# A change to a kernel

A Trainium2 kernel in raw Bass. Each change is traced through the code before it is run; then its result is given, and at the end why.

## The inputs

From the reference program:

~~~python
kernel_name = 'mk_prb_d1_jaxref_r4_5be171'
~~~

The reference program's inputs, by name, type and shape:

~~~text
L0_attn_x: float32 [8, 512, 256]
L0_attn_WQ: float32 [256, 256]
L0_attn_WK: float32 [256, 256]
L0_attn_WV: float32 [256, 256]
L0_attn_WO: float32 [256, 256]
L0_ffn_Wq: float32 [16, 256, 64]
L0_ffn_Wk: float32 [16, 256, 64]
L0_ffn_Wv: float32 [16, 8, 256, 64]
L0_ffn_Wo: float32 [16, 8, 64, 256]
L0_ffn_Wsel_v: float32 [16, 8, 256]
L0_ffn_Wsel_o: float32 [16, 8, 256]
L0_ffn_ln1_g: float32 [256]
L0_ffn_ln1_b: float32 [256]
L0_ffn_ln2_g: float32 [256]
L0_ffn_ln2_b: float32 [256]
L0_ffn_W1: float32 [256, 1024]
L0_ffn_b1: float32 [1024]
L0_ffn_W2: float32 [1024, 256]
L0_ffn_b2: float32 [256]
~~~

## The kernel

This version passes the check below. Parts that the changes do not touch are left out, as marked.

~~~python
from contextlib import ExitStack
import concourse.bass as bass
from concourse import mybir
B, S, D = 8, 512, 256
H = 16
CA = D // H
P, E = 64, 8
F = 1024
NROT = 32
HALF = NROT // 2
EPS = 1e-5
NP = 128
TT = S // NP
KC = D // NP
FC = F // NP
HP = H // 2
NQK = 4 * P
NA = 6 * CA
NG = 4 * E
NPROJ = NQK + NA + NG
STK = 6 * CA
STRIP = 2 * CA
BIG = 1e30
SIG_ONE = 17.4
PAIRS = B * HP
SLOTS = 8
UNITS = 2 * SLOTS
PRO, FIRST, INNER, LAST, TAIL = range(5)
BEHIND = ("R", "AT", "AC", "ON", "U", "UH", "UL", "J", "YA")
AHEAD = ("P", "V", "QK", "ST", "QH", "QL", "SO", "RP", "RS", "PA", "PB", "VN", "SQ", "SK", "EX", "CH")
PE_FILL = [[("R", 0), ("AT", 0), ("P", 0)],
           [("AC", 0), ("P", 1), ("P", 2), ("P", 3)],
           [("J", 0), ("J", 1)],
           [("J", 2), ("J", 3), ("V", 0)],
           [("V", 1), ("J", 4), ("V", 2)],
           [("V", 3), ("J", 5), ("V", 4)],
           [("QK", 0), ("QK", 1), ("J", 6), ("V", 5)],
           [("V", 6), ("J", 7), ("ST", 0), ("ST", 1), ("V", 7)]]
ACT_FILL = [[("AT", 0), ("UH", 0), ("P", 0)],
            [("AC", 0), ("UH", 1), ("P", 1), ("P", 2), ("P", 3), ("EX", 0)],
            [("UH", 2), ("UH", 3)],
            [("UH", 4)],
            [("UH", 5)],
            [("UH", 6)],
            [("QH", 0), ("QH", 1), ("UH", 7)],
            [("SO", 0), ("SO", 1)]]
DVE_FILL = [[("ON", 0), ("U", 0), ("U", 1)],
            [("U", 2)],
            [("CH", 0), ("U", 3)],
            [("CH", 1), ("U", 4)],
            [("V", 0), ("V", 1), ("U", 5)],
            [("V", 2), ("U", 6), ("V", 3)],
            [("RECIP", 0), ("V", 4), ("QL", 0), ("QL", 1), ("U", 7)],
            [("V", 5), ("V", 6), ("YA", 0), ("V", 7)]]
POOL_FILL = [[("VC", 0), ("UL", 0)],
             [("VA", 0), ("UL", 1)],
             [("RP", 0), ("UL", 2), ("UL", 3)],
             [("RS", 0), ("UL", 4), ("PA", 0)],
             [("UL", 5), ("PB", 0), ("VN", 0)],
             [("UL", 6), ("SQ", 0)],
             [("SK", 0), ("UL", 7), ("RD", 0)],
             []]
V_ORDER = [(0, 0), (0, 1), (1, 0), (1, 1), (0, 2), (0, 3), (1, 2), (1, 3)]
def present(kind, job):
    if job[0] in BEHIND:
        return kind in (INNER, LAST, TAIL)
    if job[0] in AHEAD:
        return kind in (PRO, FIRST, INNER)
    return kind in (FIRST, INNER, LAST)
def fill(kind, table, s):
    return [j for j in table[s] if present(kind, j)]
def fills(kind, table):
    jobs = [j for s in range(SLOTS) for j in fill(kind, table, s)]
    return sorted(jobs, key=lambda j: j[0] in ("QK", "ST", "QH", "QL", "SO")) if kind == PRO else jobs
W_JOBS = {k: [j for j in fills(k, PE_FILL) if j[0] in ("AT", "AC", "P", "V", "QK")] for k in range(5)}
NW = len(W_JOBS[INNER])
W_BASE = {PRO: 0, FIRST: len(W_JOBS[PRO]), INNER: len(W_JOBS[PRO]) + len(W_JOBS[FIRST]) - NW}
W_BASE[LAST] = W_BASE[INNER]
W_BASE[TAIL] = W_BASE[LAST] + len(W_JOBS[LAST])
def w_at(kind, it, job):
    i = W_BASE[kind] + W_JOBS[kind].index(job)
    return i % 2, it * (NW // 2) + i // 2, it * NW + i
def t_jobs(kind, bank):
    out = []
    for s in range(SLOTS):
        for j in fill(kind, PE_FILL, s):
            if (j[0] == "R" and bank == 0) or j == ("ST", bank):
                out.append(j)
        if kind in (FIRST, INNER, LAST):
            out.append(("turn", s))
    return out
T_JOBS = {(k, i): t_jobs(k, i) for k in range(5) for i in range(2)}
NT = [len(T_JOBS[INNER, i]) for i in range(2)]
T_BASE = {}
for i in range(2):
    T_BASE[PRO, i] = 0
    T_BASE[FIRST, i] = len(T_JOBS[PRO, i])
    T_BASE[INNER, i] = T_BASE[LAST, i] = T_BASE[FIRST, i] + len(T_JOBS[FIRST, i]) - NT[i]
    T_BASE[TAIL, i] = T_BASE[LAST, i] + len(T_JOBS[LAST, i])
def t_at(kind, it, bank, job):
    return it * NT[bank] + T_BASE[kind, bank] + T_JOBS[kind, bank].index(job)
def build(nc, x, wqk, wv, wo, w_out, w1, w2, b1, rows, ident, ident_h, mask, rope, rank, out):
    f32, bf16, f32r = mybir.dt.float32, mybir.dt.bfloat16, mybir.dt.float32r
    ALU, ACT, AX = mybir.AluOpType, mybir.ActivationFunctionType, mybir.AxisListType
    x_v = x.rearrange("b (t p) d -> b p t d", p=NP)
    out_v = out.rearrange("b (t p) d -> b p t d", p=NP)
    xs_d = nc.dram_tensor("xs_d", (B, 2, NP, S * KC), f32).ap()
    go_d = nc.dram_tensor("go_d", (PAIRS, 2, E, S), f32).ap()
    a_d = nc.dram_tensor("a_d", (B, 2, HP, 2, STRIP, S), f32).ap()
    rden_d = nc.dram_tensor("rden_d", (B, H, S), f32).ap()
    with ExitStack() as ctx:
        def sb(name, shape, dt=f32):
            return ctx.enter_context(nc.sbuf_tensor(name, shape, dt))
        def sem(name):
            return ctx.enter_context(nc.semaphore(name))
        ident_sb = sb("ident_sb", [NP, NP])
        ident_hb = sb("ident_hb", [NP, NP], bf16)
        mask_sb = sb("mask_sb", [NP, NP], bf16)
        rope_sb = sb("rope_sb", [NP, 2, TT, HALF])
        rank_sb = sb("rank_sb", [NP, E])
        b1_sb = sb("b1_sb", [NP, FC])
        zero_hb = sb("zero_hb", [NP, S], bf16)
        primer = sb("primer", [1, 8])
        wq_st = sb("wq_st", [NP, KC * NPROJ])
        st = sb("st", [NP, 2, 2 * S])
        wq_h = sb("wq_h", [NP, KC, NPROJ], f32r)
        wq_l = sb("wq_l", [NP, KC, NPROJ], f32r)
        wv_h = sb("wv_h", [NP, 2, KC, S], f32r)
        wv_l = sb("wv_l", [NP, 2, KC, S], f32r)
        wo_h = sb("wo_h", [NP, E, D], f32r)
        wo_l = sb("wo_l", [NP, E, D], f32r)
        xx = sb("xx", [NP, 2, 2, KC, S // 2], f32r)
        y_sb = sb("y_sb", [NP, B, KC, S])
        gv = sb("gv", [NP, TT, 2, E])
        go_rows = sb("go_rows", [NP, TT * 2 * E])
        go_turned = sb("go_turned", [NP, TT * 2 * E])
        go = sb("go", [NP, E, S])
        raw = sb("raw", [NP, TT, NPROJ])
        rot = sb("rot", [NP, 4, TT, 4, HALF])
        part = sb("part", [NP, 4, TT, 3, CA], bf16)
        stack = sb("stack", [NP, 4, TT, 6, CA], bf16)
        stackT = sb("stackT", [STK, 4, S], bf16)
        q_h = sb("q_h", [NP, S], f32r)
        q_l = sb("q_l", [NP, S], f32r)
        k_h = sb("k_h", [NP, S], f32r)
        k_l = sb("k_l", [NP, S], f32r)
        vm = sb("vm", [NP, 2, S])
        v_next = sb("v_next", [NP, TT, 2, P])
        v_sb = sb("v_sb", [NP, TT, 2, P])
        va_next = sb("va_next", [NP, TT, 2, CA])
        va = sb("va", [NP, TT, 2, STRIP])
        nmax = sb("nmax", [NP, UNITS])
        den = sb("den", [NP, TT, 2])
        rden = sb("rden", [NP, TT, 2])
        rden_w = sb("rden_w", [NP, TT, 2, P])
        probs = sb("probs", [NP, 2, 2, S])
        pt_e = sb("pt_e", [NP, 2, TT, S])
        pt_c = sb("pt_c", [NP, 2, TT, S])
        oo = sb("oo", [NP, 2, S])
        uf = sb("uf", [NP, 2, S])
        u_h = sb("u_h", [NP, 2, S], f32r)
        u_l = sb("u_l", [NP, 2, S], f32r)
        a_out = sb("a_out", [4 * STRIP, S])
        stats = sb("stats", [NP, TT, 6])
        mv = sb("mv", [NP, TT, 2])
        var = sb("var", [NP, TT])
        root = sb("root", [NP, TT])
        rstd = sb("rstd", [NP, TT])
        best = sb("best", [NP, TT * 4])
        rest = rot[:, 0].rearrange("q t g c -> q g t c")
        pe8 = pt_e[:].rearrange("q j t s -> q (j t) s")
        pc8 = pt_c[:].rearrange("q j t s -> q (j t) s")
        def rows_view(ap):
            return ap.rearrange("q a (c n) -> q (a c) n", n=D)
        x_sb = [rows_view(pc8[:, 2 * i:2 * i + 2]) for i in range(2)]
        xn = [rows_view(pc8[:, 4 + 2 * i:6 + 2 * i]) for i in range(2)]
        x_high = [(q_h[:], k_h[:]), (u_h[:, 0], u_h[:, 1])]
        x_low = [(q_l[:], k_l[:]), (u_l[:, 0], u_l[:, 1])]
        level, one, two, odds = (vm[:, i // 2, i % 2 * (S // 2):i % 2 * (S // 2) + TT * NG].rearrange("q (t n) -> q t n", t=TT) for i in range(4))
        w1_sb = go[:, 0:4].rearrange("q (k a) s -> q k (a s)", k=KC)
        w2_sb = go[:, 4:8].rearrange("q a (c n) -> q (a c) n", n=D)
        hT = pe8
        x_c = x_sb
        s1 = [rows_view(probs[:, 0]), rows_view(pc8[:, 4:6])]
        s1T = probs[:, 1]
        acc = rows_view(pc8[:, 6:8])
        aT = uf
        aT_late = rot[:].rearrange("q a t g c -> q (a t g c)").rearrange("q (k s) -> q k s", k=KC)
        rden_b = oo
        rows_sb = raw[:].rearrange("q t n -> q (t n)")[:, 0:5 * D].rearrange("q (r n) -> q r n", n=D)
        w_out_sb = vm[:, 0].rearrange("q (k n) -> q k n", k=KC)
        fin = st[:, 0].rearrange("q (t n) -> q t n", t=TT)
        den_all, rden_all = st[:, 1].rearrange("q (g s) -> q g s", g=2), st[:, 0, 0:S]
        bank = [ctx.enter_context(nc.psum_tensor(f"bank{i}", [NP, S], f32)) for i in range(8)]
        ybank = bank[0:2]
        sbank = bank[2:4]
        tbank = bank[4:6]
        wbank = bank[6:8]
        consts_in = sem("consts_in")
        zeroed = sem("zeroed")
        xa_in = [sem("xa_in0"), sem("xa_in1")]
        wq_in = sem("wq_in")
        st_in = [sem("st_in0"), sem("st_in1")]
        wsplit_step = sem("wsplit_step")
        wq_split = sem("wq_split")
        wv_split = [sem("wv_split0"), sem("wv_split1")]
        wo_split = [sem("wo_split0"), sem("wo_split1")]
        norm_step = sem("norm_step")
        xn_ready = sem("xn_ready")
        var_ready = sem("var_ready")
        root_ready = sem("root_ready")
        a_full = [sem(f"a_full{i}") for i in range(4)]
        a_free = [sem(f"a_free{i}") for i in range(4)]
        a_step = sem("a_step")
        xh_ready = sem("xh_ready")
        xl_ready = sem("xl_ready")
        xs_out = [sem("xs_out0"), sem("xs_out1")]
        x_in = [sem("x_in0"), sem("x_in1")]
        odds_ready = sem("odds_ready")
        choose_step = sem("choose_step")
        go_ready = sem("go_ready")
        go_stored = sem("go_stored")
        go_in = [sem("go_in0"), sem("go_in1")]
        w_full = sem("w_full")
        w_free = [sem("w_free0"), sem("w_free1")]
        t_full = [sem("t_full0"), sem("t_full1")]
        t_free = [sem("t_free0"), sem("t_free1")]
        s_full = sem("s_full")
        nmax_ready = sem("nmax_ready")
        exp_done = sem("exp_done")
        qk_high = sem("qk_high")
        rope_ready = sem("rope_ready")
        stack_ready = sem("stack_ready")
        pool_step = sem("pool_step")
        v_ready = sem("v_ready")
        vc_ready = sem("vc_ready")
        rden_ready = sem("rden_ready")
        rden_wide = sem("rden_wide")
        u_ready = sem("u_ready")
        uh_done = sem("uh_done")
        ul_done = sem("ul_done")
        o_done = sem("o_done")
        y_free = sem("y_free")
        a_stored = sem("a_stored")
        den_in = sem("den_in")
        rden_made = sem("rden_made")
        rden_out = sem("rden_out")
        c_in = sem("c_in")
        xc_in = [sem("xc_in0"), sem("xc_in1")]
        aT_in = sem("aT_in")
        aT_ready = sem("aT_ready")
        c_full = {n: sem("c_full_" + n) for n in ("w0", "w1", "y0", "y1", "f0", "f1", "z0", "z1")}
        c_free = {n: sem("c_free_" + n) for n in ("w0", "w1", "y0", "y1", "f0", "f1", "z0", "z1")}
        s1_ready = sem("s1_ready")
        acc_ready = sem("acc_ready")
        resid_ready = sem("resid_ready")
        fin_step = sem("fin_step")
        fin_ready = sem("fin_ready")
# ... lines 259 to 261 left out
        def s1T_at(b):
            return max(0, 2 * b - 1)
        def wo_at(b):
            return 2 * b + 2 if b < B - 1 else 2 * b + 1
        block = ctx.enter_context(nc.Block())
        @block.sync
        def _(sp):
# ... lines 269 to 271 left out
            def load_wq(p):
                sp.dma_start(wq_st[:], wqk[bass.ds(p, 1)].rearrange("o q c -> (o q) c")).then_inc(wq_in, 16)
            def load_wv(p, j):
                sp.dma_start(st[:, j], wv[bass.ds(p, 1), :, j].rearrange("o q c -> (o q) c")).then_inc(st_in[j], 16)
            def load_wo(p, j):
                sp.dma_start(st[:, j], wo[bass.ds(p, 1), :, j].rearrange("o q c -> (o q) c")).then_inc(st_in[j], 16)
            def load_x_rows(b):
                sp.dma_start(x_sb[b % 2], x_v[b]).then_inc(xa_in[b % 2], 16)
# ... lines 280 to 299 left out
            def load_x(b, half):
                sp.dma_start(xx.bitcast(f32)[:, half].rearrange("q l k c -> q (l k c)"), xs_d[bass.ds(b, 1), half].rearrange("o q c -> (o q) c")).then_inc(x_in[half], 16)
            def store_go(n):
                sp.wait_ge(go_ready, n + 1)
                for a in range(4):
                    sp.dma_start(go_d[bass.ds(n, 1)].rearrange("o j e (u v a c) -> (o v) (j e) u a c", u=2, v=2, a=4)[:, :, :, a, :],
                                 go_turned[a * 32:(a + 1) * 32, :].rearrange("q (u c) -> q u c", u=2)).then_inc(go_stored, 16)
            def load_go(n, half):
                es = slice(half * E // 2, (half + 1) * E // 2)
                sp.wait_ge(go_stored, n * 64 + 64)
                for j in range(2):
                    sp.dma_start(go[j * P:(j + 1) * P, es, :], go_d[bass.ds(n, 1), j, es, :].to_broadcast([P, E // 2, S])).then_inc(go_in[half], 16)
            def store_a(p, b, kind, it):
                at, prior, _ = w_at(kind, it, ("AC", 0))
                sp.wait_ge(w_free[at], prior + 1)
                for g in range(2):
                    sp.dma_start(a_d[bass.ds(b, 1), g, bass.ds(p, 1)].rearrange("o r j c s -> (o r j c) s"), a_out[2 * g * STRIP:2 * (g + 1) * STRIP, :]).then_inc(a_stored, 16)
            def v_full(kind, it, i):
                sp.wait_ge(w_full, w_at(kind, it, ("V", i))[2] + 1)
# ... lines 319 to 350 left out
            def middle(p):
                with sp.Fori(1, B - 2) as b:
                    body(p, b, INNER, before=(p, b - 1), after=(p, b + 2))
            def ends(p):
                body(p, B - 2, INNER, before=(p, B - 3), after=(p + 1, 0), weights=True)
                body(p, B - 1, INNER, before=(p, B - 2), after=(p + 1, 1), more=True)
# ... lines 357 to 383 left out
            def load_aT(b):
                for k in range(KC):
                    for g in range(2):
                        sp.dma_start((aT, aT_late)[g][:, k], a_d[b, g, k * HP // 2:(k + 1) * HP // 2, :, 0:CA, :].rearrange("p j c s -> (p j) c s")).then_inc(aT_in, 16)
                    sp.dma_start(rden_b[:, k], rden_d[b, k * HP:(k + 1) * HP].unsqueeze(1).to_broadcast([HP, CA, S])).then_inc(aT_in, 16)
# ... lines 389 to 405 left out
        def _(pool):
# ... lines 407 to 411 left out
            def halves(high, low, src, zeros, step, done):
                nc.gpsimd.tensor_tensor(high, src, zeros, ALU.add).then_inc(wsplit_step, 1)
                pool.wait_ge(wsplit_step, step)
                nc.gpsimd.tensor_tensor(low, src, high.bitcast(f32), ALU.subtract).then_inc(done, 1)
            def split_wq(p):
                pool.wait_ge(wq_in, 16 * p + 16)
                halves(wq_h[:], wq_l[:], wq_st[:].rearrange("q (k n) -> q k n", k=KC),
                       zero_hb[:, None, 0:NPROJ].to_broadcast([NP, KC, NPROJ]), 5 * p + 1, wq_split)
            def split_wv(p, j):
                pool.wait_ge(st_in[j], 32 * p + 16)
                halves(wv_h[:, j], wv_l[:, j], st[:, j].rearrange("q (k n) -> q k n", k=KC),
                       zero_hb[:, None, :].to_broadcast([NP, KC, S]), 5 * p + 2 + j, wv_split[j])
            def split_wo(p, j):
                pool.wait_ge(st_in[j], 32 * p + 32)
                es = slice(j * E // 2, (j + 1) * E // 2)
                halves(wo_h[:, es].rearrange("q (a e) d -> q a (e d)", a=2), wo_l[:, es].rearrange("q (a e) d -> q a (e d)", a=2),
                       st[:, j].rearrange("q (a n) -> q a n", a=2),
                       zero_hb[:, None, :].to_broadcast([NP, 2, S]), 5 * p + 4 + j, wo_split[j])
            def split_x(b):
                for k in range(KC):
                    pool.wait_ge(xh_ready, KC * b + k + 1)
                    low = nc.gpsimd.tensor_tensor(x_low[b % 2][k], y_sb[:, b, k], x_high[b % 2][k].bitcast(f32), ALU.subtract)
                low.then_inc(xl_ready, 1)
# ... lines 435 to 440 left out
            def body(kind, it, p=None, wv_next=False, wo_now=False):
                n = it + 1 if kind != PRO else 0
                def step(k):
                    pool.wait_ge(pool_step, n * 5 + k)
                def proj_done():
                    for t in (TT - 2, TT - 1):
                        at, prior, _ = w_at(kind, it, ("P", t))
                        pool.wait_ge(w_free[at], prior + 1)
# ... lines 449 to 456 left out
                def do(job):
                    name, e = job
                    if name == "VC":
                        if kind != FIRST:
                            pool.wait_ge(w_full, w_at(kind, it, ("AT", 0))[2] + 1)
                        pool.wait_ge(v_ready, it * 8 + 8)
                        nc.gpsimd.tensor_tensor(v_sb[:].rearrange("q t j c -> q (t j c)"), v_next[:].rearrange("q t j c -> q (t j c)"), zero_hb[:], ALU.add).then_inc(vc_ready, 1)
                    elif name == "VA":
                        if kind != FIRST:
                            pool.wait_ge(w_full, w_at(kind, it, ("AC", 0))[2] + 1)
                        pool.wait_ge(stack_ready, it + 1)
                        nc.gpsimd.tensor_tensor(va[:, :, :, 0:CA], va_next[:], zero_hb[:, 0:TT * 2 * CA].rearrange("q (t j c) -> q t j c", t=TT, j=2), ALU.add).then_inc(vc_ready, 1)
                    elif name == "UL":
                        of = it - 1 if kind != TAIL else it
                        pool.wait_ge(uh_done, of * E + e + 1)
# ... lines 472 to 478 left out
                    elif name == "RP":
# ... lines 480 to 485 left out
                        nc.gpsimd.tensor_tensor(rot[:, 3], c, cos, ALU.mult).then_inc(pool_step, 1)
                    elif name == "RS":
                        step(1)
                        nc.gpsimd.tensor_tensor(a, rot[:, 0], rot[:, 1], ALU.subtract)
                        nc.gpsimd.tensor_tensor(c, rot[:, 2], rot[:, 3], ALU.add).then_inc(rope_ready, 1)
                    elif name == "PA":
                        nc.gpsimd.tensor_tensor(part[:, :, :, 0, :], src, zeros, ALU.add).then_inc(pool_step, 1)
                        step(2)
# ... lines 494 to 557 left out
        def _(pe):
            pe.wait_ge(consts_in, 6 * 16)
            pe.wait_ge(zeroed, 3)
            def turn_in(b):
                pe.wait_ge(xn_ready, b + 1)
                for k in range(KC):
                    i = b % 2 * KC + k
                    if b > 1:
                        pe.wait_ge(a_free[i], b // 2)
                    for t in range(TT):
                        mm = nc.tensor.transpose(bank[i][:, t * NP:(t + 1) * NP], xn[b % 2][:, t, k * NP:(k + 1) * NP], ident_sb[:])
                    mm.then_inc(a_full[i], 1)
# ... lines 570 to 573 left out
            def three(out, chunks):
                n = 0
                for lh, ll, rh, rl in chunks:
                    for lhs, rhs in ((lh, rh), (lh, rl), (ll, rh)):
                        n += 1
                        last = nc.tensor.matmul(out, lhs, rhs, start=n == 1, stop=n == 3 * len(chunks))
                return last
# ... lines 581 to 596 left out
            def body(kind, it):
                n = it + 1 if kind != PRO else 0
                of = it if kind == TAIL else it - 1
                def w_bank(job):
                    at, prior, _ = w_at(kind, it, job)
                    if kind != PRO or W_JOBS[PRO].index(job) > 1:
                        pe.wait_ge(w_free[at], prior)
                    return wbank[at]
                def t_bank(i, job):
                    if kind != PRO:
                        pe.wait_ge(t_free[i], t_at(kind, it, i, job))
                    return tbank[i]
                def turn(s):
                    for j in range(2):
                        o = t_bank(j, ("turn", s))
                        pe.wait_ge(exp_done, it * UNITS + 2 * s + j + 1)
                        for c in range(TT if s % 2 == 0 else s // 2 + 1):
                            mm = nc.tensor.transpose(o[:, c * NP:(c + 1) * NP], probs[:, s % 2, j, c * NP:(c + 1) * NP], ident_sb[:])
                        mm.then_inc(t_full[j], 1)
                def project(t):
                    o = w_bank(("P", t))
                    if t == 0:
                        pe.wait_ge(wq_split, (n >> 3) + 1)
                    if t % 2 == 0:
                        pe.wait_ge(x_in[t // 2], 16 * n + 16)
                    c = slice(t % 2 * NP, (t % 2 + 1) * NP)
                    three(o[:, 0:NPROJ], [(xx[:, t // 2, 0, k, c], xx[:, t // 2, 1, k, c], wq_h[:, k], wq_l[:, k]) for k in range(KC)]).then_inc(w_full, 1)
                def values(i):
                    j, t = V_ORDER[i]
                    o = w_bank(("V", i))
                    if i in (0, 2):
                        pe.wait_ge(wv_split[j], (n >> 3) + 1)
                    c = slice(t % 2 * NP, (t % 2 + 1) * NP)
                    three(o[:], [(xx[:, t // 2, 0, k, c], xx[:, t // 2, 1, k, c], wv_h[:, j, k], wv_l[:, j, k]) for k in range(KC)]).then_inc(w_full, 1)
                def turn_heads(i):
                    o = w_bank(("QK", i))
                    pe.wait_ge(rope_ready, n + 1)
                    for t in range(TT):
                        mm = nc.tensor.transpose(o[:, t * NP:(t + 1) * NP], raw[:, t, i * NP:(i + 1) * NP], ident_sb[:])
                    mm.then_inc(w_full, 1)
                def turn_stack(i):
                    o = t_bank(i, ("ST", i))
                    pe.wait_ge(stack_ready, n + 1)
                    for g in range(2):
                        for t in range(TT):
                            mm = nc.tensor.transpose(o.bitcast(bf16)[0:STK, (g * TT + t) * NP:(g * TT + t + 1) * NP],
                                                     stack[:, 2 * i + g, t].rearrange("q s c -> q (s c)"), ident_hb[:])
                    mm.then_inc(t_full[i], 1)
                def turn_rden():
                    o = t_bank(0, ("R", 0))
                    pe.wait_ge(rden_wide, of + 1)
                    for t in range(TT):
                        mm = nc.tensor.transpose(o[:, t * NP:(t + 1) * NP], rden_w[:, t].rearrange("q j c -> q (j c)"), ident_sb[:])
                    mm.then_inc(t_full[0], 1)
                def turned_before(s):
                    for i in range(2):
                        if kind == TAIL:
                            pe.wait_ge(t_free[i], t_at(LAST, it, i, ("turn", s)) + 1)
                        else:
                            pe.wait_ge(t_free[i], t_at(INNER, it, i, ("turn", s)) + 1 - NT[i])
                def attend():
                    o = w_bank(("AT", 0))
                    pe.wait_ge(vc_ready, 2 * of + 1)
                    turned_before(6)
                    for k in range(TT):
                        for j in range(2):
                            mm = nc.tensor.matmul(o[j * P:(j + 1) * P, :], v_sb[:, k, j, :], pt_e[:, j, k, :], start=k == 0, stop=k == TT - 1)
                    mm.then_inc(w_full, 1)
                def attend_causal():
                    o = w_bank(("AC", 0))
                    pe.wait_ge(vc_ready, 2 * of + 2)
                    turned_before(7)
                    for ks in ((0, 1), (3, 2)):
                        for g, k in enumerate(ks):
                            for j in range(2):
                                c = slice((2 * g + j) * STRIP, (2 * g + j + 1) * STRIP)
                                mm = nc.tensor.matmul(o[c, k * NP:S], va[:, k, j, :], pt_c[:, j, k, k * NP:S], start=k < 2, stop=k > 1, skip_group_check=True)
                    mm.then_inc(w_full, 1)
# ... lines 675 to 687 left out
                def do(job):
# ... lines 689 to 691 left out
                    elif name == "V":
                        values(i)
                    elif name == "QK":
                        turn_heads(i)
                    elif name == "ST":
                        turn_stack(i)
                    elif name == "R":
                        turn_rden()
                    elif name == "AT":
                        attend()
                    elif name == "AC":
                        attend_causal()
                    else:
                        mix(i)
                def heads_ready():
                    for i in range(2):
                        at, prior, _ = w_at(kind, it, ("QK", i))
                        pe.wait_ge(w_free[at], prior + 1)
                    pe.wait_ge(qk_high, 2 * n + 2)
                def stack_turned():
                    for i in range(2):
                        if kind == FIRST:
                            pe.wait_ge(t_free[i], t_at(PRO, 0, i, ("ST", i)) + 1)
                        elif kind == INNER or kind == LAST:
                            pe.wait_ge(t_free[i], t_at(INNER, it, i, ("ST", i)) + 1 - NT[i])
# ... lines 717 to 742 left out
            for i in range(2):
                at, prior, _ = w_at(TAIL, PAIRS - 1, (("AT", "AC")[i], 0))
                pe.wait_ge(w_free[at], prior + 1)
            for i in range(2):
                pe.wait_ge(t_free[i], t_at(LAST, PAIRS - 1, i, ("turn", 7)) + 1)
            pe.wait_ge(t_free[0], t_at(TAIL, PAIRS - 1, 0, ("R", 0)) + 1)
            def c_bank(name, at):
                if at > 0:
                    pe.wait_ge(c_free[name], at)
                return cbank[name]
            def turn_y(b):
                for i in range(2):
                    o = c_bank(f"y{i}", b)
                    for t in (2 * i, 2 * i + 1):
                        for k in range(KC):
                            mm = nc.tensor.transpose(o[:, (t % 2) * D + k * NP:(t % 2) * D + (k + 1) * NP], y_sb[:, b, k, t * NP:(t + 1) * NP], ident_sb[:])
                    mm.then_inc(c_full[f"y{i}"], 1)
            def turn_s1(b):
                pe.wait_ge(s1_ready, b + 1)
                for k in range(KC):
                    o = c_bank(f"w{k}", s1T_at(b))
                    for t in range(TT):
                        mm = nc.tensor.transpose(o[:, t * NP:(t + 1) * NP], s1[b % 2][:, t, k * NP:(k + 1) * NP], ident_sb[:])
                    mm.then_inc(c_full[f"w{k}"], 1)
            def hidden(b, f):
                if f == 0:
                    for k in range(KC):
                        pe.wait_ge(c_free[f"w{k}"], s1T_at(b) + 1)
                o = c_bank(f"f{f % 2}", b * (FC // 2) + f // 2)
                for k in range(KC):
                    mm = nc.tensor.matmul(o[:], w1_sb[:, k, f * NP:(f + 1) * NP], s1T[:, k, :], start=k == 0, stop=k == KC - 1)
                mm.then_inc(c_full[f"f{f % 2}"], 1)
            def rows_of(name, at, lhs, w, chunks):
                for i in range(2):
                    o = c_bank(f"{name}{i}", at)
                    for t in (2 * i, 2 * i + 1):
                        for k in range(chunks):
                            mm = nc.tensor.matmul(o[:, (t % 2) * D:(t % 2 + 1) * D], lhs[:, k, t * NP:(t + 1) * NP], w[:, k, :], start=k == 0, stop=k == chunks - 1)
                    mm.then_inc(c_full[f"{name}{i}"], 1)
# ... lines 782 to 797 left out
        def _(act):
            act.wait_ge(consts_in, 6 * 16)
            nc.scalar.activation(primer[:, 0:1], ident_sb[0:1, 0:1], ACT.Copy).then_inc(a_stored, 16)
            def roots(n):
                act.wait_ge(var_ready, n + 1)
                nc.scalar.activation(root[:], var[:], ACT.Sqrt).then_inc(root_ready, 1)
            def turned_in(b):
                if b > 1:
                    act.wait_ge(xs_out[b % 2], 64 * (b // 2))
                for k in range(KC):
                    i = b % 2 * KC + k
                    act.wait_ge(a_full[i], b // 2 + 1)
                    nc.scalar.activation(y_sb[:, b, k, :], bank[i][:], ACT.Copy).then_inc(a_step, 1)
                    act.wait_ge(a_step, KC * b + k + 1)
                    nc.scalar.activation(x_high[b % 2][k], bank[i][:], ACT.Copy).then_inc(a_free[i], 1)
                    act.wait_ge(a_free[i], b // 2 + 1)
                    nc.scalar.activation(primer[:, 1:2], ident_sb[0:1, 0:1], ACT.Copy).then_inc(xh_ready, 1)
# ... lines 815 to 817 left out
            def exps(s, n):
                qt, w = s // 2, S if s % 2 == 0 else (s // 2 + 1) * NP
                for j in range(2):
                    act.wait_ge(nmax_ready, n * UNITS + 2 * s + j + 1)
                    kw = {"accum_out": den[:, qt, j:j + 1]} if s % 2 == 0 else {}
                    nc.scalar.activation(probs[:, s % 2, j, 0:w], sbank[j][:, 0:w], ACT.Exp, bias=nmax[:, 2 * s + j:2 * s + j + 1], **kw).then_inc(exp_done, 1)
            def body(kind, it):
                n = it + 1 if kind != PRO else 0
                of = it if kind == TAIL else it - 1
                def turned(s):
                    qt = s // 2
                    m = TT if s % 2 == 0 else qt + 1
                    dst = pt_e if s % 2 == 0 else pt_c
                    for j in range(2):
                        act.wait_ge(t_full[j], t_at(kind, it, j, ("turn", s)) + 1)
                        nc.scalar.activation(dst[:, j, 0:m, qt * NP:(qt + 1) * NP], tbank[j][:, 0:m * NP].rearrange("q (c m) -> q c m", m=NP),
                                             ACT.Copy).then_inc(t_free[j], 1)
                def w_filled(job):
                    at, prior, total = w_at(kind, it, job)
                    act.wait_ge(w_full, total + 1)
                    return wbank[at], w_free[at]
                def do(job):
                    name, i = job
                    if name == "P":
# ... lines 842 to 845 left out
                        nc.scalar.activation(raw[:, i, :], o[:, 0:NPROJ], ACT.Copy).then_inc(free, 1)
                    elif name == "EX":
                        for t in range(TT):
                            at, prior, _ = w_at(kind, it, ("P", t))
# ... lines 850 to 852 left out
                        nc.scalar.activation(odds, raw[:, :, NQK + NA:], ACT.Exp, scale=-1.0).then_inc(odds_ready, 1)
                    elif name == "QH":
                        o, _ = w_filled(("QK", i))
                        nc.scalar.activation((q_h, k_h)[i][:], o[:], ACT.Copy, scale=(P ** -0.5, 1.0)[i]).then_inc(qk_high, 1)
                    elif name == "SO":
                        act.wait_ge(t_full[i], t_at(kind, it, i, ("ST", i)) + 1)
                        nc.scalar.activation(stackT[:, 2 * i:2 * i + 2, :], tbank[i].bitcast(bf16)[0:STK, :].rearrange("q (g s) -> q g s", g=2),
                                             ACT.Copy, scale=(CA ** -0.5, 1.0)[i]).then_inc(t_free[i], 1)
                    elif name == "AT":
                        o, free = w_filled(job)
                        nc.scalar.activation(oo[:, 0], o[:], ACT.Copy).then_inc(free, 1)
                    elif name == "AC":
                        o, free = w_filled(job)
                        act.wait_ge(a_stored, 32 * of + 16)
# ... lines 867 to 871 left out
                if kind in (PRO, TAIL):
                    for job in fills(kind, ACT_FILL):
                        do(job)
                    if kind == PRO:
                        exps(0, 0)
                    return
                for s in range(SLOTS):
                    if s < SLOTS - 1:
                        exps(s + 1, it)
                    elif kind != LAST:
                        exps(0, n)
                    for job in fill(kind, ACT_FILL, s):
                        do(job)
                    turned(s)
# ... lines 886 to 891 left out
            def s1_out(b):
                for k in range(KC):
                    act.wait_ge(c_full[f"w{k}"], s1T_at(b) + 1)
                    nc.scalar.activation(s1T[:, k, :], cbank[f"w{k}"][:], ACT.Copy).then_inc(c_free[f"w{k}"], 1)
# ... lines 896 to 909 left out
        def _(dve):
# ... lines 911 to 914 left out
            def made(ins):
                nonlocal nb
                nb += 1
                ins.then_inc(norm_step, 1)
                dve.wait_ge(norm_step, nb)
# ... lines 920 to 936 left out
            def norm_in(b):
                dve.wait_ge(xa_in[b % 2], 16 * (b // 2) + 16)
                if b > 1:
                    dve.wait_ge(a_full[b % 2 * KC + 1], b // 2)
                normalize(xn[b % 2], lambda t: x_sb[b % 2][:, t, :], b).then_inc(xn_ready, 1)
            for b in range(B):
                norm_in(b)
            CHOOSE = 17
            n_c = 0
            def row_max(s, n):
                w = S if s % 2 == 0 else (s // 2 + 1) * NP
                for j in range(2):
                    dve.wait_ge(s_full, n * UNITS + 2 * s + j + 1)
                    nc.vector.tensor_reduce(nmax[:, 2 * s + j:2 * s + j + 1], sbank[j][:, 0:w], AX.X, ALU.max, negate=True).then_inc(nmax_ready, 1)
            def body(kind, it):
                n = it + 1 if kind != PRO else 0
                of = it if kind == TAIL else it - 1
                def w_filled(job):
                    at, prior, total = w_at(kind, it, job)
                    dve.wait_ge(w_full, total + 1)
                    return wbank[at], w_free[at], prior + 1
                def v_gate(i):
                    j, t = V_ORDER[i]
                    o, free, count = w_filled(("V", i))
                    if i == 0:
                        if kind != PRO:
                            dve.wait_ge(vc_ready, 2 * n)
                    g = gv[:, t, j:j + 1, :].to_broadcast([NP, P, E])
                    m = vm[:, i % 2].rearrange("q (c e) -> q c e", e=E)
                    nc.vector.tensor_tensor(m, o[:].rearrange("q (c e) -> q c e", e=E), g, ALU.mult).then_inc(free, 1)
                    dve.wait_ge(free, count)
                    nc.vector.tensor_reduce(v_next[:, t, j, :], m, AX.X, ALU.add).then_inc(v_ready, 1)
# ... lines 969 to 971 left out
                    def step(ins):
                        nonlocal n_c
                        n_c += 1
                        ins.then_inc(choose_step, 1)
                        dve.wait_ge(choose_step, n * CHOOSE + n_c)
                    def groups(ap):
                        return ap.rearrange("q t (g e) -> q t g e", e=E)
# ... lines 979 to 981 left out
                    def first_best(dst):
                        step(nc.vector.tensor_reduce(top, groups(level), AX.X, ALU.max))
                        step(nc.vector.tensor_tensor(groups(dst), groups(level), top_b, ALU.is_equal))
                        step(nc.vector.tensor_tensor(groups(dst), groups(dst), rank_b, ALU.mult))
                        step(nc.vector.tensor_reduce(top, groups(dst), AX.X, ALU.max))
                        step(nc.vector.tensor_tensor(groups(dst), groups(dst), top_b, ALU.is_equal))
# ... lines 988 to 1007 left out
                def do(job):
                    name, i = job
                    if name == "V":
                        v_gate(i)
                    elif name == "CH":
                        choose(i)
                    elif name == "QL":
                        o, free, _ = w_filled(("QK", i))
                        dve.wait_ge(qk_high, 2 * n + i + 1)
                        if i == 0:
# ... lines 1018 to 1020 left out
                        last.then_inc(free, 1)
                    elif name == "RECIP":
                        dve.wait_ge(exp_done, it * UNITS + 14)
                        if kind != FIRST:
                            dve.wait_ge(rden_wide, it)
                        nc.vector.reciprocal(rden[:].rearrange("q t j -> q (t j)"), den[:].rearrange("q t j -> q (t j)")).then_inc(rden_ready, 1)
                    elif name == "ON":
                        _, free, count = w_filled(("AT", 0))
                        dve.wait_ge(free, count)
                        r = t_at(kind, it, 0, ("R", 0)) + 1
# ... lines 1031 to 1065 left out
            def row(i):
                return rows_sb[:, i:i + 1, :].to_broadcast([NP, TT, D])
            def first_norm(b, n):
                for i in range(2):
                    dve.wait_ge(c_full[f"y{i}"], b + 1)
                if b > 1:
                    dve.wait_ge(acc_ready, b - 1)
                last = normalize(s1[b % 2], lambda t: cbank[f"y{t // 2}"][:, (t % 2) * D:(t % 2 + 1) * D], n)
                made(last)
                for i in range(2):
                    nc.vector.memset(primer[:, 3 + i:4 + i], 0.0).then_inc(c_free[f"y{i}"], 1)
                made(nc.vector.tensor_tensor(s1[b % 2], s1[b % 2], row(0), ALU.mult))
                nc.vector.tensor_tensor(s1[b % 2], s1[b % 2], row(1), ALU.add).then_inc(s1_ready, 1)
            def with_bias(b):
                dve.wait_ge(s1_ready, b + 1)
                for k in range(KC):
                    dve.wait_ge(c_full[f"w{k}"], s1T_at(b) + 1)
                made(nc.vector.tensor_tensor(s1[b % 2], s1[b % 2], row(4), ALU.add))
# ... lines 1084 to 1109 left out
def kernel(**inputs):
# ... lines 1111 to 1116 left out
    def chunks(w):
        return np.ascontiguousarray(w.reshape(-1, NP, w.shape[1]).transpose(1, 0, 2))
# ... lines 1119 to 1144 left out
    args = [nc.dram_tensor("in_" + k, v.shape, mb.dt.from_np(v.dtype), kind="ExternalInput").ap() for k, v in arrays.items()]
    out = nc.dram_tensor("out", (B, S, D), mb.dt.float32, kind="ExternalOutput").ap()
# ... lines 1147 to 1150 left out
~~~

## The check

Each version is built for the chip and then run in the instruction-level simulator with its race detector on. The run must end, and the outputs must be finite and agree with the reference within bounds. A version can fail by a data race, a semaphore race, a deadlock, NaN or inf, wrong values, a read of memory that it has not written, or a refusal by the build. The simulator fills memory that was never written with NaN and refuses most reads of bytes that still belong to an earlier tile.

## Change 1, to the kernel above

~~~diff
--- before.py
+++ after.py
@@ -34,28 +34,28 @@
            [("J", 2), ("J", 3), ("V", 0)],
            [("V", 1), ("J", 4), ("V", 2)],
            [("V", 3), ("J", 5), ("V", 4)],
-           [("QK", 0), ("QK", 1), ("J", 6), ("V", 5)],
+           [("QK", 0), ("J", 6), ("QK", 1), ("V", 5)],
            [("V", 6), ("J", 7), ("ST", 0), ("ST", 1), ("V", 7)]]
-ACT_FILL = [[("AT", 0), ("UH", 0), ("P", 0)],
-            [("AC", 0), ("UH", 1), ("P", 1), ("P", 2), ("P", 3), ("EX", 0)],
+ACT_FILL = [[("AT", 0), ("UH", 0), ("P", 0), ("UH", 1)],
+            [("AC", 0), ("P", 1), ("P", 2), ("P", 3), ("EX", 0)],
             [("UH", 2), ("UH", 3)],
             [("UH", 4)],
             [("UH", 5)],
             [("UH", 6)],
-            [("QH", 0), ("QH", 1), ("UH", 7)],
+            [("QH", 0), ("UH", 7), ("QH", 1)],
             [("SO", 0), ("SO", 1)]]
 DVE_FILL = [[("ON", 0), ("U", 0), ("U", 1)],
             [("U", 2)],
             [("CH", 0), ("U", 3)],
-            [("CH", 1), ("U", 4)],
+            [("U", 4), ("CH", 1)],
             [("V", 0), ("V", 1), ("U", 5)],
             [("V", 2), ("U", 6), ("V", 3)],
-            [("RECIP", 0), ("V", 4), ("QL", 0), ("QL", 1), ("U", 7)],
-            [("V", 5), ("V", 6), ("YA", 0), ("V", 7)]]
+            [("V", 4), ("QL", 0), ("QL", 1), ("U", 7)],
+            [("V", 5), ("RECIP", 0), ("V", 6), ("YA", 0), ("V", 7)]]
 POOL_FILL = [[("VC", 0), ("UL", 0)],
              [("VA", 0), ("UL", 1)],
              [("RP", 0), ("UL", 2), ("UL", 3)],
-             [("RS", 0), ("UL", 4), ("PA", 0)],
+             [("UL", 4), ("RS", 0), ("PA", 0)],
              [("UL", 5), ("PB", 0), ("VN", 0)],
              [("UL", 6), ("SQ", 0)],
              [("SK", 0), ("UL", 7), ("RD", 0)],
~~~

### Trace

**Step 1. The hunks.**
- `PE_FILL` slot 6: `("J", 6)` moves between `("QK", 0)` and `("QK", 1)`. To check: the `wbank` order and `w_at`.
- `ACT_FILL` slots 0 and 1: `("UH", 1)` moves from behind `("AC", 0)` to behind `("P", 0)`. Touches `u_h` and `uh_done`.
- `ACT_FILL` slot 6: `("UH", 7)` moves between `("QH", 0)` and `("QH", 1)`. Touches `u_h`, `qk_high`, `uh_done`.
- `DVE_FILL` slot 3: `("U", 4)` moves before `("CH", 1)`. Touches `uf`, `go_ready`, `choose_step`.
- `DVE_FILL` slots 6 and 7: `("RECIP", 0)` moves from the head of slot 6 to behind `("V", 5)` in slot 7. Touches `den`, `rden`, `rden_ready`.
- `POOL_FILL` slot 3: `("UL", 4)` moves before `("RS", 0)`. Touches `u_l`, `ul_done`, `rope_ready`.

**Step 2. PE slot 6 and the index tables.** `W_JOBS` keeps only `("AT", "AC", "P", "V", "QK")`, so a moved `J` changes no index. The sequence QK0, QK1, V5 stays, and NW and the parity of `w_at` with it. `T_JOBS` takes only R, ST and turns. J6 needs halves made by UH6 and UL6; UH6 sits in ACT slot 5, and UL6 in Pool slot 5, so nothing there waits on QK1 as far as the printed tables show.

**Step 3. UH1 in ACT slot 0.** Does UH1 wait on something that ACT does only later? U1 is on VectorE in slot 0, behind ON and U0. ON waits for `w_full` and `free` of AT, which ACT copies at the head of slot 0. The order UH0, UH1, UH2 holds, so Pool's `pool.wait_ge(uh_done, of * E + e + 1)` keeps its counts. UH's own waits are left out; no cycle appears in the printed lines.

**Step 4. ACT slot 6, an INNER pair.** ACT now issues QH0, UH7, QH1. VectorE's slot 6 is V4, QL0, QL1, U7. QL i has `dve.wait_ge(qk_high, 2 * n + i + 1)`, so QL1 needs 2n+2. `qk_high` rises only in QH: `.then_inc(qk_high, 1)`, with 2n+1 at QH0 and 2n+2 at QH1.

UH7 makes the high half of what U7 writes, and `u_ready` is the semaphore for it; the exact wait is in left-out lines. With that wait, UH7 needs U7, U7 stands behind QL1 on an in-order queue, QL1 needs QH1, and QH1 stands behind UH7. That closes a cycle. Without it UH7 would read `uf` unordered.

When is it met? `present` excludes UH from FIRST, since it is in `BEHIND`, and excludes QH from LAST and TAIL. The cycle therefore first stands in INNER, at it = 1. The body with it = 0 runs to its end without it.

**Step 5. U4 before CH1.** U4 is for the pair before, so it reads `go` loaded by an earlier `store_go` and `load_go`; it does not need this pair's CH1. UH4 in ACT slot 3 gets U4 sooner. The `choose_step` count `n * CHOOSE + n_c` runs over CH0 and CH1 only, and their order holds. Closed, as far as printed.

**Step 6. RECIP, its inputs and consumer.** RECIP is in neither list, so it is present in FIRST, INNER and LAST. It waits `dve.wait_ge(exp_done, it * UNITS + 14)`. The even steps s = 0, 2, 4, 6 write `den[:, qt, j:j + 1]`; the s = 6 pair ends at 2·6+2 = 14, so all eight columns are made. The consumer RD is last in Pool slot 6 with slot 7 empty, so a later `rden_ready` only delays Pool. No cycle there.

**Step 7. RECIP, the next writer of `den`.** What holds back the next pair's first exponentials until RECIP has read `den`? In ACT slot 7, for any kind but LAST, `exps(0, n)` comes first. It runs `nc.scalar.activation(probs[:, s % 2, j, 0:w], ..., **kw)` with `accum_out` = `den[:, 0, j:j + 1]`. Its only wait is `act.wait_ge(nmax_ready, n * UNITS + 2 * s + j + 1)`. No wait on `rden_ready` is in `exps`. So the order can only come from VectorE placing `row_max(0, n)` behind RECIP.

**Step 8. Where `row_max(0, n)` stands.** The VectorE slot loop is left out, but printed waits bound it. ACT slot 6 first runs `exps(7, it)`, needing `row_max(7)`, and only then QH0. VectorE's QL0 in slot 6 waits for QH0. So in the passing kernel `row_max(7)` must be issued before slot 6's QL0; at the end of slot 6 it would hang. With one loop over the slots, the maximum for s+1 therefore stands ahead of the fills of slot s, and `row_max(0, n)` ahead of slot 7's fills. An end-of-slot placement one slot further ahead would also come before slot 7.

Before the change RECIP, in slot 6, preceded that maximum, and `nmax_ready` carried the order to ACT. Now VectorE runs `row_max(0, n)`, V5, RECIP.

**Step 9. Pair 0 with numbers.** Kind FIRST, it = 0, n = 1. RECIP waits `exp_done` ≥ 14. ACT slot 6 brings it to 16 with `exps(7, 0)`. In slot 7 `row_max(0, 1)` raises `nmax_ready` to 17 and 18, and ACT writes `den[:, 0, 0:1]` and `den[:, 0, 1:2]`. VectorE meanwhile does V5's multiply and reduce and then reads all of `den`.

Does V5 give an edge? It waits on `w_full` from TensorE's slot 6, which says nothing of `exps(0, 1)`. The `exp_done` wait at 14 does not order increments 17 and 18. The Trainium skill's overview page states that engines run in parallel and that unsynchronised access to the same memory is a real hazard. ScalarE writes and VectorE reads the same bytes with neither ordered before the other; the row sums of query tile 0 may also belong to the next pair.

**Step 10. UL4 before RS on Pool.** UL4 needs UH4 (ACT slot 3), which needs U4 (VectorE slot 3), now at the head of its fills. RS raises `rope_ready`, which QK needs only in slot 6. RS still waits `step(1)` behind RP. No cycle.

**Step 11. Weighing.** Two faults stand. The unordered accesses to `den` occur in pair 0 at slot 7, for every timing, resting on the placement of `row_max` derived in step 8. The cycle QL1, QH1, UH7, U7 stands only at the first INNER pair, later in the run, and rests partly on UH's unseen wait. The forecast is that the race on `den` is met first, with the hang as the second candidate.

Verdict before the run: it fails with a data race (chance of passing: 3 in 100).

### Result

The version failed with a data race.

~~~text
RaceCondition: Single-core race (core 0)
READ(den) without proper synchronization with prior op WRITE(den) which is Activation instruction #104, but this READ is only synchronized with Activation instructions through #101.
Prior Instruction I-4276 : ACT Activation wait:S[nmax_ready]>=17 out=[dt.float32@probs_set:[[2048, 128], [1, 512]], dt.float32@den_set:[[8, 128], [1, 1]]] in=[dt.float32@bank2_set:[[512, 128], [1, 512]], dt.float32@nmax_set:[[16, 128], [1, 1]], 1, 0] func=ActivationFunctionType.Exp  update:S[exp_done]++1
Current Instruction I-5254 : DVE Reciprocal wait:S[exp_done]>=14 out=[dt.float32@rden_set:[[8, 128], [1, 8]]] in=[dt.float32@den_set:[[8, 128], [1, 8]]]  update:S[rden_ready]++1
~~~

## Trying a fix

Steps 7 to 9 found this: ScalarE's `exps(0, 1)`, I-4276, waits only `nmax_ready` >= 17 and writes `den`, while the Reciprocal's `exp_done` >= 14 covers nothing later. RECIP must precede `row_max(0, n)`; the end of slot 6 does that. Step 4's cycle is mended too: U7 goes before QL1.

~~~diff
--- before.py
+++ after.py
@@ -51,6 +51,6 @@
             [("V", 0), ("V", 1), ("U", 5)],
             [("V", 2), ("U", 6), ("V", 3)],
-            [("V", 4), ("QL", 0), ("QL", 1), ("U", 7)],
-            [("V", 5), ("RECIP", 0), ("V", 6), ("YA", 0), ("V", 7)]]
+            [("V", 4), ("QL", 0), ("U", 7), ("QL", 1), ("RECIP", 0)],
+            [("V", 5), ("V", 6), ("YA", 0), ("V", 7)]]
 POOL_FILL = [[("VC", 0), ("UL", 0)],
              [("VA", 0), ("UL", 1)],
~~~

With RECIP ahead of slot 7, the later maximum's `nmax_ready` increment carries its read of `den` to ScalarE. U7 now needs only QL0 and so QH0 before it, so UH7 and then QH1 can follow. The risks are left-out waits of U and UH, the unseen place of `row_max`, and the loads of `go` that U4 needs before CH1. These look smaller than the closed faults. Chance of passing: 85 in 100.

The patched version passed the check.

The run confirms the patch as a whole; the patched version was not run on a chip. It cures the race but gives up the move of RECIP behind V5. "RECIP must precede `row_max(0, n)`" is too strong: an `rden_ready` wait before `exps(0, n)` would likely serve too. "U7 now needs only QL0" is false: V4 also precedes it. Moving U7 rests on UH7's left-out wait, and no run tested it alone.

## Why change 1 failed

A semaphore orders a reader before the next writer only if the writer waits for an increment that the reader itself makes, or that an instruction ordered behind the reader makes. The rule comes from the code and the message. Before the change, VectorE's own order gave this protection. The cycle's rule: two in-order queues must not each place what the other awaits behind their own wait.

A chip could be harmed (not run): engines run in parallel, says the overview page of the Trainium skill, so the first query tile could be divided by the next pair's sums.

The trace in hindsight. The forecast was right, by the real cause. Steps 7 to 9 decided it. Step 8 inferred the place of `row_max` from left-out lines; the message and the passing run agree with it. Steps 3, 4 and 5 rested in part on left-out lines.

The cycle of step 4 was not reached by the failing run. The patched version's `("QL", 0), ("U", 7), ("QL", 1)` removes it; its presence in the failing version stays likely, not run.

To carry over. When a reader such as RECIP moves past the instruction that raises a semaphore for the next writer of its input, look for another wait that holds that writer back; a wait on past writes does not.
